# Last chunk's down projection produced in token layout, with the final step split by sequence across the engines

A Trainium2 kernel in raw Bass, reviewed for correctness before it was run.

## The reference

~~~python
import numpy as np
import jax
import jax.numpy as jnp
def _softmax(x, axis=-1):
    return jax.nn.softmax(x, axis=axis)
def _gelu(x):
    return jax.nn.gelu(x, approximate=True)
def _silu(x):
    return jax.nn.silu(x)
def _sigmoid(x):
    return jax.nn.sigmoid(x)
def _layernorm(x, axis=-1, eps=1e-05):
    m = jnp.mean(x, axis=axis, keepdims=True)
    v = jnp.var(x, axis=axis, keepdims=True)
    return (x - m) / jnp.sqrt(v + eps)
def _scatter_add(tgt, idx, src, axis=0):
    return tgt.at[idx].add(src)
def _segment_sum(src, seg, n):
    return jax.ops.segment_sum(src, seg, n)
kernel_name = 'mk_flamingo_gated_d1_seqx_r8_09de60'
def setup_inputs(seed: int=0):
    np.random.seed(seed)
    _w = jnp.asarray
    def _rec_inputs():
        import jax
        import jax.numpy as jnp
        _rk = jax.random.key(seed)
        x = -0.000125 + 0.9999 * jax.random.normal(jax.random.fold_in(_rk, 1), (8, 256, 256), jnp.float32)
        _lenS = 256 - jax.random.randint(jax.random.fold_in(_rk, 7), (8,), 0, max(1, 256 // 4) + 1, jnp.int32)
        _lenS2 = 64 - jax.random.randint(jax.random.fold_in(_rk, 8), (8,), 0, max(1, 64 // 4) + 1, jnp.int32)
        _ctx_2048P = jax.random.normal(jax.random.fold_in(_rk, 11), (8, 16, 256), jnp.float32)
        _ctx_2048c = jax.random.dirichlet(jax.random.fold_in(_rk, 511), 0.3 * jnp.ones((16,), jnp.float32), (8, 64))
        _ctx_2048t = jnp.einsum('bsk,bkd->bsd', _ctx_2048c, _ctx_2048P)
        _ctx_2048t = _ctx_2048t * jax.lax.rsqrt(jnp.mean(jnp.square(_ctx_2048t)) + 1e-12) * 0.953939
        ctx_2048 = 0.00222621 + 0.99962 * (_ctx_2048t + 0.3 * jax.random.normal(jax.random.fold_in(_rk, 611), (8, 64, 256), jnp.float32))
        itok_Sx4_0_63 = jax.random.randint(jax.random.fold_in(_rk, 12), (256, 4), 0, 64, jnp.int32)
        _g = jax.random.normal(jax.random.fold_in(_rk, 9001), (2, 1), jnp.float32)
        _g = jnp.sign(_g) * jnp.maximum(jnp.abs(_g), 1.0) + (_g == 0) * 1.0
        g_xattn = _g[0]
        g_ffn = _g[1]
        return (x, ctx_2048, itok_Sx4_0_63, g_xattn, g_ffn)
    x, ctx_2048, itok_Sx4_0_63, g_xattn, g_ffn = _rec_inputs()
    def _L0_xattn_setup():
        import math
        import jax, jax.numpy as jnp
        import numpy as np
        B, S, D, N, K, TOPK = (4, 512, 256, 64, 4, 2)
        key = jax.random.key(seed)
        k0, k1, k2, k3, k4 = jax.random.split(key, 5)
        token_states = jax.random.normal(k0, (B, S, D), dtype=jnp.float32)
        set_states = jax.random.normal(k1, (B, N, D), dtype=jnp.float32)
        desc_router = jax.random.normal(k2, (N, D), dtype=jnp.float32)
        token_to_sets = jax.random.randint(k3, (S, K), 0, N)
        bound = 1.0 / math.sqrt(D)
        W_q = jax.random.uniform(k4, (D, D), jnp.float32, -bound, bound)
        b_q = jnp.zeros((D,), jnp.float32)
        return {'token_states': token_states, 'set_states': set_states, 'desc_router': desc_router, 'W_q': W_q, 'b_q': b_q, 'token_to_sets': token_to_sets}
    _L0_xattn_all = _L0_xattn_setup()
    _L0_xattn_in = {k: v for k, v in _L0_xattn_all.items() if k in ('desc_router', 'W_q', 'b_q')}
    del _L0_xattn_all
    def _L0_ffn_setup():
        import jax, jax.numpy as jnp
        import numpy as np
        BLOCK_SIZE = 32
        HIDDEN_SIZE = 256
        MLP_DIM = 2048
        NVFP4_LUT = jnp.array([0.0, 0.5, 1.0, 1.5, 2.0, 3.0, 4.0, 6.0, 0.0, -0.5, -1.0, -1.5, -2.0, -3.0, -4.0, -6.0], dtype=jnp.float32)
        def dequant_nvfp4(W_packed, scales, block=BLOCK_SIZE):
            N = W_packed.shape[0]
            low = W_packed & 15
            high = W_packed >> 4 & 15
            idx = jnp.stack([low, high], axis=-1).reshape(N, -1)
            vals = NVFP4_LUT[idx]
            K = vals.shape[1]
            vals = vals.reshape(N, K // block, block) * scales[:, :, None]
            return vals.reshape(N, K)
        key = jax.random.key(seed)
        ks = jax.random.split(key, 7)
        x = jax.random.normal(ks[0], (4, 32, HIDDEN_SIZE), dtype=jnp.float32)
        gate_W_packed = jax.random.randint(ks[1], (MLP_DIM, HIDDEN_SIZE // 2), 0, 32, dtype=jnp.int32)
        gate_scales = jax.random.uniform(ks[2], (MLP_DIM, HIDDEN_SIZE // BLOCK_SIZE), dtype=jnp.float32) * 0.1 + 0.001
        up_W_packed = jax.random.randint(ks[3], (MLP_DIM, HIDDEN_SIZE // 2), 0, 32, dtype=jnp.int32)
        up_scales = jax.random.uniform(ks[4], (MLP_DIM, HIDDEN_SIZE // BLOCK_SIZE), dtype=jnp.float32) * 0.1 + 0.001
        down_W_packed = jax.random.randint(ks[5], (HIDDEN_SIZE, MLP_DIM // 2), 0, 32, dtype=jnp.int32)
        down_scales = jax.random.uniform(ks[6], (HIDDEN_SIZE, MLP_DIM // BLOCK_SIZE), dtype=jnp.float32) * 0.1 + 0.001
        return {'x': x, 'gate_W_packed': gate_W_packed, 'gate_scales': gate_scales, 'up_W_packed': up_W_packed, 'up_scales': up_scales, 'down_W_packed': down_W_packed, 'down_scales': down_scales}
    _L0_ffn_all = _L0_ffn_setup()
    _L0_ffn_in = {k: v for k, v in _L0_ffn_all.items() if k in ('gate_W_packed', 'gate_scales', 'up_W_packed', 'up_scales', 'down_W_packed', 'down_scales')}
    del _L0_ffn_all
    return {'x': x, 'ctx_2048': ctx_2048, 'itok_Sx4_0_63': itok_Sx4_0_63, 'g_xattn': g_xattn, 'g_ffn': g_ffn, 'L0_xattn_desc_router': _L0_xattn_in['desc_router'], 'L0_xattn_W_q': _L0_xattn_in['W_q'], 'L0_xattn_b_q': _L0_xattn_in['b_q'], 'L0_ffn_gate_W_packed': _L0_ffn_in['gate_W_packed'], 'L0_ffn_gate_scales': _L0_ffn_in['gate_scales'], 'L0_ffn_up_W_packed': _L0_ffn_in['up_W_packed'], 'L0_ffn_up_scales': _L0_ffn_in['up_scales'], 'L0_ffn_down_W_packed': _L0_ffn_in['down_W_packed'], 'L0_ffn_down_scales': _L0_ffn_in['down_scales']}
def reference(x, ctx_2048, itok_Sx4_0_63, g_xattn, g_ffn, L0_xattn_desc_router, L0_xattn_W_q, L0_xattn_b_q, L0_ffn_gate_W_packed, L0_ffn_gate_scales, L0_ffn_up_W_packed, L0_ffn_up_scales, L0_ffn_down_W_packed, L0_ffn_down_scales):
    import jax
    import jax.numpy as jnp
    def _L0_xattn_ref(token_states, set_states, desc_router, W_q, b_q, token_to_sets):
        import math
        import jax, jax.numpy as jnp
        import numpy as np
        B, S, D, N, K, TOPK = (4, 512, 256, 64, 4, 2)
        batch, seq_len, d = token_states.shape
        num_sets = set_states.shape[1]
        scale = 1.0 / math.sqrt(d)
        q = jnp.einsum('bsd,ed->bse', token_states, W_q) + b_q
        scores = jnp.einsum('bse,ne->bsn', q, desc_router) * scale
        valid = token_to_sets >= 0
        mask = ((token_to_sets[:, :, None] == jnp.arange(num_sets)[None, None, :]) & valid[:, :, None]).any(axis=1)
        neg_inf = jnp.array(-jnp.inf, scores.dtype)
        scores = jnp.where(mask[None, :, :], scores, neg_inf)
        topk_vals, topk_idx = jax.lax.top_k(scores, TOPK)
        b_i = jnp.arange(batch)[:, None, None]
        s_i = jnp.arange(seq_len)[None, :, None]
        scores = jnp.full_like(scores, neg_inf).at[b_i, s_i, topk_idx].set(topk_vals)
        weights = jax.nn.softmax(scores, axis=-1)
        return jnp.einsum('bsn,bnd->bsd', weights, set_states)
    def _L0_ffn_ref(x, gate_W_packed, gate_scales, up_W_packed, up_scales, down_W_packed, down_scales):
        import jax, jax.numpy as jnp
        import numpy as np
        BLOCK_SIZE = 32
        HIDDEN_SIZE = 256
        MLP_DIM = 2048
        NVFP4_LUT = jnp.array([0.0, 0.5, 1.0, 1.5, 2.0, 3.0, 4.0, 6.0, 0.0, -0.5, -1.0, -1.5, -2.0, -3.0, -4.0, -6.0], dtype=jnp.float32)
        def dequant_nvfp4(W_packed, scales, block=BLOCK_SIZE):
            N = W_packed.shape[0]
            low = W_packed & 15
            high = W_packed >> 4 & 15
            idx = jnp.stack([low, high], axis=-1).reshape(N, -1)
            vals = NVFP4_LUT[idx]
            K = vals.shape[1]
            vals = vals.reshape(N, K // block, block) * scales[:, :, None]
            return vals.reshape(N, K)
        B, S, H = x.shape
        xt = x.reshape(B * S, H)
        Wg = dequant_nvfp4(gate_W_packed, gate_scales)
        Wu = dequant_nvfp4(up_W_packed, up_scales)
        Wd = dequant_nvfp4(down_W_packed, down_scales)
        gate = jnp.einsum('th,nh->tn', xt, Wg)
        up = jnp.einsum('th,nh->tn', xt, Wu)
        gelu = jnp.tanh(0.7978845608028654 * (gate + 0.044715 * gate ** 3)) * gate * 0.5 + gate * 0.5
        inter = gelu * up
        out = jnp.einsum('tn,hn->th', inter, Wd)
        return out.reshape(B, S, H)
    x = x + jnp.tanh(g_xattn[0]) * _L0_xattn_ref(_layernorm(x, axis=-1), ctx_2048, L0_xattn_desc_router, L0_xattn_W_q, L0_xattn_b_q, itok_Sx4_0_63)
    x = x + jnp.tanh(g_ffn[0]) * _L0_ffn_ref(_layernorm(x, axis=-1), L0_ffn_gate_W_packed, L0_ffn_gate_scales, L0_ffn_up_W_packed, L0_ffn_up_scales, L0_ffn_down_W_packed, L0_ffn_down_scales)
    return x
_drawn_inputs = setup_inputs
def setup_inputs(seed=0):
    import zlib
    import numpy as np
    out = dict(_drawn_inputs(seed))
    spreads = {'L0_xattn_b_q': (0.0, 0.1)}
    factors = {}
    for name, (base, spread) in spreads.items():
        noise = np.random.default_rng([zlib.crc32(name.encode()), seed]).standard_normal(out[name].shape)
        drawn = base * np.exp(spread * noise) if base else spread * noise
        out[name] = jnp.asarray(drawn.astype(out[name].dtype))
    for name, factor in factors.items():
        out[name] = (out[name] * factor).astype(out[name].dtype)
    return out
~~~

## The kernel before

This version passed the check below.

Parts that the change does not touch are left out, as marked.

~~~python
from contextlib import ExitStack
import concourse.bass as bass
from concourse import mybir
ALU = mybir.AluOpType
ACT = mybir.ActivationFunctionType
AXIS = mybir.AxisListType
F32 = mybir.dt.float32
F32R = mybir.dt.float32r
BF16 = mybir.dt.bfloat16
I32 = mybir.dt.int32
U32 = mybir.dt.uint32
U8 = mybir.dt.uint8
F8E5 = mybir.dt.float8e5
P = 128
LN_EPS = 1e-5
MASKED = -3.0e38
GELU_CUBIC = 0.044715
GELU_SCALE = 0.7978845608028654
LOW_NIBBLES = 0x0F0F0F0F
CODE_BITS = 0x8E8E8E8E - (1 << 32)
FP4_SHIFT = 16384.0
def build_program(
# ... lines 23 to 38 left out
):
    BATCH, SEQ, D = x.shape
    SETS = ctx_sets.shape[1]
    PICKS = token_sets.shape[1]
    MLP = gate_packed.shape[0]
    KT = D // P
    HALVES = SEQ // P
    CB = 2
    CHUNKS = BATCH // CB
    ST = SEQ
    TOK = CB * ST
    UNITS = MLP // P
    STEPS = CHUNKS * UNITS
    PAIRS = UNITS // 2
    SECTIONS = ((0, 1), (1, 2), (2, 4), (4, 6), (6, 8))
    BLK = 32
    SEGS = 6
    CODES = SEGS * P
    NB = 2 * P // BLK
    GU = 4 * P
    RING = 2
    BANKS = 4
    LAG = 2
    SCORE_SCALE = float(D) ** -0.5
# ... lines 63 to 66 left out
    AT_OUT = (12, 15)
# ... lines 68 to 74 left out
    with ExitStack() as stack:
        def sb(name, shape, dt=F32):
            return stack.enter_context(nc.sbuf_tensor(name, shape, dt))
        def psum(name, shape):
            return stack.enter_context(nc.psum_tensor(name, shape, F32))
        def sem(name):
            return stack.enter_context(nc.semaphore(name))
# ... lines 82 to 193 left out
        probs_turned = sem("probs_turned")
        probs_copied = sem("probs_copied")
        attended = sem("attended")
        x_copied = sem("x_copied")
        shift_2_ready = sem("shift_2_ready")
        var_2_ready = sem("var_2_ready")
        rstd_2_ready = sem("rstd_2_ready")
        normed_ready = sem("normed_ready")
        ln2_turned = sem("ln2_turned")
        xt_hi_ready = sem("xt_hi_ready")
        xt_lo_ready = sem("xt_lo_ready")
        gate_done = sem("gate_done")
        up_done = sem("up_done")
        cubic_done = sem("cubic_done")
        tanh_done = sem("tanh_done")
        squared = sem("squared")
        gated = sem("gated")
        inter_done = sem("inter_done")
        inter_hi = sem("inter_hi")
        inter_lo = sem("inter_lo")
        down_done = sem("down_done")
        acc_copied = sem("acc_copied")
        out_turned = sem("out_turned")
        out_ready = sem("out_ready")
        def next_sequences(c, n, stage):
            begin = seq_begin(c)
            return [(c + 1) * CB + i for i in range(CB) if c + 1 < CHUNKS and n == begin[i] + stage]
        def tile_of(u):
            return 3 * (u // 2) + u % 2
        def down_tile_of(u):
            return 3 * (u // 2) + 2
        def tiles_after_gate(n):
            return [tile_of(n + 2)] if n % 2 == 1 and 1 < n and n + 2 < UNITS else []
        def tiles_after_up(n):
            return ([down_tile_of(2)] if n == 2 else []) + ([tile_of(n + 2)] if n % 2 == 0 and 0 < n and n + 2 < UNITS else [])
        def tiles_after_down(n):
            return [down_tile_of(n + 2)] if n % 2 == 1 and n > 1 and n + 2 < UNITS else []
        BANK, BEFORE, holder = {}, {}, {}
        def place(what, bank):
            BANK[what], BEFORE[what] = bank, holder.get(bank)
            holder[bank] = what
        for what, bank in ((("tile", 0), 3), (("tile", 1), 2), (("tile", 2), 1), (("gate", 0), 0), (("up", 0), 1),
                           (("gate", 1), 2), (("up", 1), 3)):
            place(what, bank)
        placed = 0
        for s in range(2, STEPS):
            first_chunk = s < UNITS
            for what in ([("gate", s)] + [("tile", k) for k in (tiles_after_gate(s) if first_chunk else [])]
                         + [("up", s)] + [("tile", k) for k in (tiles_after_up(s) if first_chunk else [])]
                         + [("tile", k) for k in (tiles_after_down(s) if first_chunk else [])]):
                place(what, placed % BANKS)
                placed += 1
        def bank_of(kind, i):
            if kind == "tile" and i in (3, 4):
                return acc_ps[:, i - 3, :]
            return ring_ps[:, BANK[kind, i], :]
        def normed_bank(b):
            return acc_ps[:, b, :] if b < CB else att_ps[:, b % CB, :]
        block = stack.enter_context(nc.Block())
        @block.sync
        def _(sp):
            def load_x(b0, b1, done):
                sp.dma_start(x_sb[:, b0:b1, :], x_v[:, b0:b1, :]).then_inc(done, 16)
            def load_rows(i, m, queue):
                r0, r1 = SECTIONS[i]
# ... lines 259 to 290 left out
            for b in range(BATCH):
                sp.wait_ge(out_ready, b + 1)
                sp.dma_start(out_v[:, b, :], x_sb[:, b, :]).then_inc(stored, 16)
            sp.wait_ge(stored, 16 * BATCH)
        @block.gpsimd
        def _(pool):
# ... lines 297 to 321 left out
            def scale_rows_of(r, i):
# ... lines 323 to 332 left out
                pool.tensor_tensor(w_nat[:, r % 2, i * GU:(i + 1) * GU].rearrange("p (b k) -> p b k", k=BLK // 2),
                                   codes, s, ALU.mult).then_inc(scaled, 1)
            def scale_down_of(r):
                if r == 0:
# ... lines 337 to 343 left out
                pool.tensor_tensor(w_nat[:, r % 2, 2 * GU:3 * GU].rearrange("p (i b k) -> p i b k", i=2, k=BLK // 2),
                                   codes, s, ALU.mult).then_inc(scaled, 1)
            def low_part(s):
                pool.wait_ge(inter_hi, s + 1)
                if s >= RING:
                    pool.wait_ge(down_done, s - RING + 1)
                pool.tensor_tensor(act_lo[:, s % RING, :], act[:, s % RING, :],
                                   act_hi[:, s % RING, :].bitcast(F32), ALU.subtract).then_inc(inter_lo, 1)
            def down_tile_low(r):
                pool.wait_ge(down_full, r + 1)
                full = w_nat[:, r % 2, 2 * GU:3 * GU].rearrange("p (v w) -> p v w", v=2)
                pool.tensor_tensor(w_lo[:, 2 * r:2 * r + 2, GU:CODES], full,
                                   w_hi[:, 2 * r:2 * r + 2, GU:CODES].bitcast(F32), ALU.subtract).then_inc(down_lo, 1)
            pool.wait_ge(small_loaded, 16)
            pool.tensor_copy(bq_wide[:, :, :], bq_sb[:, :].unsqueeze(2).to_broadcast([P, KT, P])).then_inc(bq_spread, 1)
            pool.wait_ge(mask_made, 1)
            pool.tensor_tensor(hits[:, 0:2], hits[:, 0:2], hits[:, 2:4], ALU.add).then_inc(mask_made, 1)
            pool.wait_ge(mask_made, 2)
            pool.tensor_tensor(allowed[:, :, :], hits[:, 0], hits[:, 1], ALU.add).then_inc(mask_made, 1)
            root_1(0)
            root_1(1)
# ... lines 365 to 369 left out
                scale_rows_of(1, i)
            root_2(1)
            down_tile_low(0)
            scale_down_of(1)
            for i in range(2):
                scale_rows_of(2, i)
            for c in range(CHUNKS):
                for n in range(UNITS):
                    s = c * UNITS + n
                    if s >= 1:
                        low_part(s - 1)
                    for b in next_sequences(c, n, STATS_1):
                        root_1(b)
                    for b in next_sequences(c, n, ADD):
                        root_2(b)
                    if c == 0 and n % 2 == 1 and n > 1 and (n + 3) // 2 < PAIRS:
                        for i in range(2):
                            scale_rows_of((n + 3) // 2, i)
                    if c == 0 and n % 2 == 0 and 2 <= n and n // 2 + 1 < PAIRS:
                        scale_down_of(n // 2 + 1)
                    if c == 0 and n % 2 == 0 and n >= 4:
                        down_tile_low(n // 2)
                    if c == 0 and n == 3:
                        down_tile_low(1)
            low_part(STEPS - 1)
        @block.scalar
        def _(sc):
            sc.dma_start(wq_sb[:, :, :], w_q.rearrange("(k p) d -> p k d", p=P)).then_inc(wq_loaded, 16)
            sc.dma_start(router_sb[:, :], router).then_inc(router_loaded, 16)
            sc.dma_start(packed[:, 0, 0:1, 2 * P:4 * P], packed_rows[1][:, 0:1, :]).then_inc(packed_loaded[0], 16)
            for m in range(2):
                sc.dma_start(scales_sb[:, :, 2 * m:2 * m + 2, :],
                             scale_rows[m].rearrange("p r (v b) -> p r v b", v=2)).then_inc(scales_loaded, 16)
            def compact(r):
                for i, (r0, _) in enumerate(SECTIONS):
                    if r == r0:
                        sc.wait_ge(packed_loaded[i], 16 * 4)
                if r >= 2:
                    sc.wait_ge(unpacked, r - 1)
                sc.activation(code_bytes[:, r % 2, :].bitcast(U8),
                              packed[:, r // 2 % 2, r % 2, :].bitcast(U8).rearrange("p (j b) -> p j b", b=4)[:, :, 0],
                              ACT.Copy).then_inc(compacted, 1)
            def rows_high(u):
                sc.wait_ge(tile_turned, tile_of(u) + 1)
                sc.activation(w_hi[:, u, 0:GU], bank_of("tile", tile_of(u)), ACT.Copy,
                              scale=FP4_SHIFT).then_inc(rows_hi, 1)
            def down_tile_high(r):
                k = 3 * r + 2
                sc.wait_ge(tile_turned, k + 1)
                tile = bank_of("tile", k)
                sc.activation(w_hi[:, 2 * r:2 * r + 2, GU:CODES], tile.rearrange("p (v w) -> p v w", v=2),
                              ACT.Copy, scale=FP4_SHIFT).then_inc(down_hi, 1)
                sc.activation(w_nat[:, r % 2, 2 * GU:3 * GU], tile, ACT.Copy, scale=FP4_SHIFT).then_inc(down_full, 1)
            def tile_high(k):
                r, t = divmod(k, 3)
# ... lines 425 to 428 left out
            def x_t_out(b):
                sc.wait_ge(x_turned, b + 1)
                sc.activation(x_t[:, b % CB, :, :], att_ps[:, b % CB, :].rearrange("p (k t) -> p k t", k=KT), ACT.Copy).then_inc(x_t_copied, 1)
            def lead_out(b):
                sc.wait_ge(lead_ready, b + 1)
                sc.activation(lead_tanh[:, b % CB, :], lead[:, b % CB, :], ACT.Tanh, scale=-0.5).then_inc(lead_tanh_ready, 1)
            def probs_out(b):
                sc.wait_ge(probs_turned, b + 1)
                if b < CB:
                    sc.activation(probs_t[0:SETS, b, :], acc_ps[0:SETS, b, ST:2 * ST], ACT.Copy).then_inc(probs_copied, 1)
                else:
                    sc.activation(probs_t[:, b % CB, 0:P], att_ps[:, b % CB, 0:P], ACT.Copy).then_inc(probs_copied, 1)
            def x_out(b):
                sc.wait_ge(normed_ready, HALVES * (b + 1))
                sc.activation(x_sb[:, b, :], att_ps[:, b % CB, :], ACT.Copy).then_inc(x_copied, 1)
            def normalise(b):
                q = b % CB
# ... lines 446 to 451 left out
            def ln2_high(b):
                sc.wait_ge(ln2_turned, b + 1)
                at = b % CB * ST
                sc.activation(xt_hi[:, b // CB % 2, :, at:at + ST], normed_bank(b).rearrange("p (k t) -> p k t", k=KT),
                              ACT.Copy).then_inc(xt_hi_ready, 1)
            def acc_out(c, slices):
                sc.wait_ge(down_done, UNITS * (c + 1))
                if c > 0:
                    sc.wait_ge(out_turned, CB * c)
                for a in slices:
                    sc.activation(out_t[:, a, :], acc_ps[:, a, :], ACT.Copy, scale=half_gate[:, 2:3]).then_inc(acc_copied, 1)
            def square(s):
                sc.wait_ge(gate_done, s + 1)
                if s >= RING:
                    sc.wait_ge(inter_lo, s - RING + 1)
                sc.activation(act[:, s % RING, :], bank_of("gate", s), ACT.Square).then_inc(squared, 1)
            def tanh(s):
                sc.wait_ge(cubic_done, s + 1)
                sc.activation(act[:, s % RING, :], act[:, s % RING, :], ACT.Tanh,
                              scale=GELU_SCALE * GELU_CUBIC).then_inc(tanh_done, 1)
            def high_part(s):
                sc.wait_ge(inter_done, s + 1)
                if s >= RING:
                    sc.wait_ge(down_done, s - RING + 1)
                sc.activation(act_hi[:, s % RING, :], act[:, s % RING, :], ACT.Copy).then_inc(inter_hi, 1)
            x_t_out(0)
            sc.wait_ge(router_turned, 1)
            sc.activation(router_t[:, :, :], acc_ps[:, 0, 0:KT * SETS].rearrange("p (k n) -> p k n", k=KT),
                          ACT.Copy).then_inc(router_copied, 1)
            sc.wait_ge(score_w_done, 1)
            sc.activation(score_w[:, :, :], acc_ps[:, 1, 0:KT * SETS].rearrange("p (k n) -> p k n", k=KT),
                          ACT.Copy, scale=SCORE_SCALE).then_inc(score_w_copied, 1)
            compact(0)
            sc.wait_ge(down_scales_loaded, 16)
            sc.activation(scales_sb[:, :, 4:6, :].rearrange("p r a b -> p a r b"), down_scales_sb[:, :, :, :],
                          ACT.Copy).then_inc(down_scales_placed, 1)
            sc.wait_ge(gates_loaded, 16 * 2)
            sc.activation(gates[:, :], gates_in[:, :], ACT.Tanh).then_inc(gates_ready, 1)
# ... lines 490 to 509 left out
            for c in range(CHUNKS):
                for n in range(UNITS):
                    s = c * UNITS + n
                    if c == 0 and n > 0:
                        for k in tiles_after_down(n - 1):
                            tile_high(k)
                    if s >= 2:
                        square(s)
                    if c == 0:
                        for k in tiles_after_gate(n):
                            tile_high(k)
                    if s >= 1:
                        high_part(s - 1)
                    for b in next_sequences(c, n, SCORE):
                        x_t_out(b)
                    for b in next_sequences(c, n, PICK):
                        lead_out(b)
                    for b in next_sequences(c, n, ATTEND):
                        probs_out(b)
                    for b in next_sequences(c, n, CENTER):
                        normalise(b)
                    for b in next_sequences(c, n, SPLIT_HI):
                        ln2_high(b)
                    if s >= 2:
                        tanh(s)
                    if c == 0:
                        for k in tiles_after_up(n):
                            tile_high(k)
                    if c == 0 and n % 2 == 1 and (n + 5) // 2 < PAIRS:
                        compact((n + 5) // 2)
                    if c > 0 and n == LAG - 1:
                        acc_out(c - 1, range(KT))
            high_part(STEPS - 1)
            acc_out(CHUNKS - 1, range(KT - 1))
        @block.vector
        def _(dve):
            reached = {}
            def mark(done, ins):
                assert done not in reached
                reached[done] = len(reached) + 1
                ins.then_inc(attn, 1)
            def after(done):
                dve.wait_ge(attn, reached[done])
            def half(b, h):
                return x_sb[:, b, h * D:(h + 1) * D]
            def input_stats(b):
                if b < CB:
                    dve.wait_ge(x_loaded[b], 16)
                elif b == CB:
                    dve.wait_ge(x_next_loaded, 16)
                elif b == 2 * CB:
                    dve.wait_ge(x_rest_loaded, 16)
                for h in range(HALVES):
                    mark(("stats", b, h), dve.bn_stats(stats_1[:, b % CB, h, :], half(b, h)))
            def input_variance(b):
                for h in range(HALVES):
                    after(("stats", b, h))
                    mark(("moments", b, h), dve.bn_aggr(moments_1[:, b % CB, h, :], stats_1[:, b % CB, h, :]))
                after(("moments", b, HALVES - 1))
                dve.tensor_scalar(var_1[:, b % CB, :], moments_1[:, b % CB, :, 1], LN_EPS, None,
                                  ALU.add).then_inc(var_1_ready, 1)
            def read_scores(b):
                q = b % CB
# ... lines 573 to 584 left out
            def find_lead(b):
                q = b % CB
                after(("top8", b))
                dve.tensor_tensor(lead[:, q, :], top8[:, q, :, 1], top8[:, q, :, 0], ALU.subtract).then_inc(lead_ready, 1)
            def find_where(b):
                q = b % CB
# ... lines 591 to 595 left out
            def weigh(b):
# ... lines 597 to 599 left out
                dve.tensor_scalar(w_first[:, q, :], lead_tanh[:, q, :], 1.0, half_gate[:, 0:1],
                                  ALU.add, ALU.mult).then_inc(weighed, 1)
            def spread(b):
                q = b % CB
# ... lines 604 to 611 left out
                after(("first", b))
                dve.tensor_tensor(probs[:, q, :, :], first[:, q, :, :], second[:, q, :, :], ALU.add).then_inc(probs_ready, 1)
            def add_attention(b):
                dve.wait_ge(attended, b + 1)
# ... lines 616 to 626 left out
            def update_variance(b):
# ... lines 628 to 631 left out
                after(("moments_2", b, HALVES - 1))
                dve.tensor_scalar(var_2[:, q, :], moments_2[:, q, :, 1], LN_EPS, None, ALU.add).then_inc(var_2_ready, 1)
            def normalise(b):
                q = b % CB
                dve.wait_ge(rstd_2_ready, b + 1)
                for h in range(HALVES):
                    dve.tensor_scalar(normed[:, q, h, :].rearrange("p (i j) -> p i j", i=2),
                                      att_ps[:, q, h * D:(h + 1) * D].rearrange("p (j i) -> p i j", i=2),
                                      moments_2[:, q, h, 0:1], rstd_2[:, q, h:h + 1],
                                      ALU.subtract, ALU.mult).then_inc(normed_ready, 1)
            def find_shift(b):
                q = b % CB
                dve.wait_ge(rstd_2_ready, b + 1)
                dve.scalar_tensor_tensor(shift_2[:, q, :], moments_2[:, q, :, 0], -1.0, rstd_2[:, q, :],
                                         ALU.mult, ALU.mult).then_inc(shift_2_ready, 1)
            def ln2_low(b):
                dve.wait_ge(xt_hi_ready, b + 1)
                at = b % CB * ST
                dve.tensor_tensor(xt_lo[:, b // CB % 2, :, at:at + ST],
                                  normed_bank(b).rearrange("p (k t) -> p k t", k=KT),
                                  xt_hi[:, b // CB % 2, :, at:at + ST].bitcast(F32), ALU.subtract).then_inc(xt_lo_ready, 1)
            def add_output(b):
                dve.wait_ge(out_turned, b + 1)
                dve.tensor_tensor(x_sb[:, b, :], att_ps[:, b % CB, :], x_sb[:, b, :], ALU.add).then_inc(out_ready, 1)
            def unpack(r, stage):
                both = nibbles[:, :, :].rearrange("p i w -> p (i w)")
# ... lines 658 to 675 left out
            def rows_low(u):
                dve.wait_ge(rows_hi, u + 1)
                dve.scalar_tensor_tensor(w_lo[:, u, 0:GU], bank_of("tile", tile_of(u)), FP4_SHIFT,
                                         w_hi[:, u, 0:GU].bitcast(F32), ALU.mult, ALU.subtract).then_inc(rows_lo, 1)
            def rows_of(tiles):
                return [2 * (k // 3) + k % 3 for k in tiles if k % 3 < 2]
            def cubic(s):
                dve.wait_ge(squared, s + 1)
                a = act[:, s % RING, :]
                dve.scalar_tensor_tensor(a, a, 1.0 / GELU_CUBIC, bank_of("gate", s), ALU.add,
                                         ALU.mult).then_inc(cubic_done, 1)
            def gated_of(s):
                dve.wait_ge(tanh_done, s + 1)
                a = act[:, s % RING, :]
                dve.scalar_tensor_tensor(a, a, 1.0, bank_of("gate", s), ALU.add, ALU.mult).then_inc(gated, 1)
            def inter_of(s):
                dve.wait_ge(up_done, s + 1)
                dve.wait_ge(gated, s + 1)
                a = act[:, s % RING, :]
                dve.tensor_tensor(a, a, bank_of("up", s), ALU.mult).then_inc(inter_done, 1)
            dve.wait_ge(wq_loaded, 16)
            mark("wq_mean", dve.tensor_reduce(wq_mean[:, :], wq_sb[:, :, :], AXIS.X, ALU.add))
# ... lines 698 to 700 left out
            for e in range(KT):
                dve.tensor_scalar(wq_sb[:, e, :], wq_sb[:, e, :], wq_mean_neg[:, e:e + 1], None,
                                  ALU.add).then_inc(wq_centered, 1)
            dve.wait_ge(iota_made, 1)
            dve.wait_ge(tokens_loaded, 16)
# ... lines 706 to 714 left out
            dve.wait_ge(mask_made, 3)
            dve.tensor_scalar(allowed[:, :, :], allowed[:, :, :], 0.5, MASKED, ALU.is_lt, ALU.mult).then_inc(mask_made, 1)
            dve.wait_ge(mask_made, 4)
            dve.wait_ge(bias_done, 1)
# ... lines 719 to 764 left out
            for c in range(CHUNKS):
                for n in range(UNITS):
                    s = c * UNITS + n
                    for b in next_sequences(c, n, SPLIT_LO):
                        ln2_low(b)
# ... lines 770 to 772 left out
                        update_variance(b)
                    for b in next_sequences(c, n, CENTER):
                        find_shift(b)
                    for b in next_sequences(c, n, STATS_1):
                        input_stats(b)
                        input_variance(b)
                    for b in next_sequences(c, n, PICK):
                        read_scores(b)
                        find_top(b)
                        find_lead(b)
                    for b in next_sequences(c, n, WEIGH):
                        find_where(b)
                        weigh(b)
                        spread(b)
                    if c == 0 and n % 2 == 0 and n > 0 and n // 2 + 2 < PAIRS:
                        for stage in range(3):
                            unpack(n // 2 + 2, stage)
                    if s >= 2:
                        cubic(s)
                    if c == 0:
                        for u in rows_of(tiles_after_gate(n)):
                            rows_low(u)
                    if s >= 2:
                        gated_of(s)
                        inter_of(s)
                    if c == 0:
                        for u in rows_of(tiles_after_up(n)):
                            rows_low(u)
                    if c > 0 and n in AT_OUT:
                        add_output((c - 1) * CB + AT_OUT.index(n))
            dve.wait_ge(down_done, STEPS)
            dve.wait_ge(out_turned, CB * (CHUNKS - 1))
            dve.tensor_scalar(out_t[:, KT - 1, :], acc_ps[:, KT - 1, :], half_gate[:, 2:3], None,
                              ALU.mult).then_inc(acc_copied, 1)
            for b in range((CHUNKS - 1) * CB, BATCH):
                add_output(b)
        @block.tensor
        def _(pe):
            def warm(times):
                for _ in range(times):
                    pe.matmul(ring_ps[:, 0, 0:2 * P], warm_src[:, 0:P], warm_src[:, :], start=True, stop=True)
            def turn_router():
                pe.wait_ge(router_loaded, 16)
                for k in range(KT):
                    i = pe.transpose(acc_ps[:, 0, k * SETS:(k + 1) * SETS], router_sb[:, k * P:(k + 1) * P],
                                     ident[0:SETS, 0:SETS])
                i.then_inc(router_turned, 1)
            def fold_router():
                pe.wait_ge(router_copied, 1)
                pe.wait_ge(wq_centered, KT)
                for k in range(KT):
                    for e in range(KT):
                        i = pe.matmul(acc_ps[:, 1, k * SETS:(k + 1) * SETS], wq_sb[:, e, k * P:(k + 1) * P],
                                      router_t[:, e, :], start=(e == 0), stop=(e == KT - 1))
                i.then_inc(score_w_done, 1)
            def fold_bias():
                pe.wait_ge(bq_spread, 1)
                for e in range(KT):
                    i = pe.matmul(acc_ps[:, 0, KT * SETS:(KT + 1) * SETS], bq_wide[:, e, :], router_t[:, e, :],
                                  start=(e == 0), stop=(e == KT - 1))
                i.then_inc(bias_done, 1)
            def turn_x(b):
                if b == 0:
                    pe.wait_ge(ident_made, 2)
                if b < CB:
                    pe.wait_ge(x_loaded[b], 16)
                else:
                    if b == CB:
                        pe.wait_ge(x_next_loaded, 16)
# ... lines 842 to 847 left out
                    if b >= 3 * CB:
                        pe.wait_ge(out_ready, b - 3 * CB + 1)
                for h in range(HALVES):
                    for k in range(KT):
# ... lines 852 to 886 left out
            def attend(b):
# ... lines 888 to 892 left out
                if b >= 3 * CB:
                    pe.wait_ge(out_ready, (b // CB - 2) * CB)
                for h in range(HALVES):
                    sets = slice(h * SETS, (h + 1) * SETS)
# ... lines 897 to 905 left out
            def bank_free(kind, i):
# ... lines 907 to 910 left out
                if what == "gate":
                    pe.wait_ge(gated, j + 1)
                elif what == "up":
                    pe.wait_ge(inter_done, j + 1)
                elif j % 3 < 2:
                    pe.wait_ge(rows_lo, 2 * (j // 3) + j % 3 + 1)
                else:
                    pe.wait_ge(down_full, j // 3 + 1)
            def turn_tile(k):
                r, t = divmod(k, 3)
                pe.wait_ge(scaled, 3 * r + (2 if t < 2 else 3))
                bank_free("tile", k)
                for o in range(4):
# ... lines 924 to 929 left out
                i.then_inc(tile_turned, 1)
            def project(c, n, m, into, tok=slice(0, TOK)):
                first, last = True, (KT - 1, 2)
                for k in range(KT):
# ... lines 934 to 938 left out
            def gate(s):
                c, n = divmod(s, UNITS)
                if c == 0:
                    pe.wait_ge(rows_lo, n + 1)
                elif n == 0:
                    pe.wait_ge(xt_lo_ready, CB * (c + 1))
                bank_free("gate", s)
                project(c, n, 0, bank_of("gate", s)).then_inc(gate_done, 1)
            def up(s):
                c, n = divmod(s, UNITS)
                bank_free("up", s)
                project(c, n, 1, bank_of("up", s)).then_inc(up_done, 1)
            def down(s):
                c, n = divmod(s, UNITS)
                pe.wait_ge(inter_hi, s + 1)
                if c == 0:
                    pe.wait_ge(down_lo, n // 2 + 1)
                if s == 0:
                    pe.wait_ge(rows_lo, 4)
                if n == 0 and c > 0:
                    pe.wait_ge(acc_copied, KT * c)
                for part in range(3):
                    if part == 2:
                        pe.wait_ge(inter_lo, s + 1)
                    for a in range(KT):
                        wt = w_lo if part == 1 else w_hi
                        h = act_lo[:, s % RING, :] if part == 2 else act_hi[:, s % RING, :]
                        i = pe.matmul(acc_ps[:, a, :], wt[:, n, GU + a * P:GU + (a + 1) * P], h,
                                      start=(n == 0 and part == 0), stop=(n == UNITS - 1 and part == 2))
                i.then_inc(down_done, 1)
            def turn_output(b):
                pe.wait_ge(acc_copied, KT * (b // CB + 1))
                if b // CB + 2 < CHUNKS:
                    pe.wait_ge(xt_lo_ready, b + 2 * CB + 1)
                    pe.wait_ge(var_2_ready, (b // CB + 3) * CB)
                if b >= (CHUNKS - 1) * CB:
                    pe.wait_ge(out_ready, b - CB + 1)
                for h in range(HALVES):
                    for a in range(KT):
                        at = h * D + a * P
                        t = (b % CB * HALVES + h) * P
                        i = pe.transpose(att_ps[:, b % CB, at:at + P], out_t[:, a, t:t + P], ident[:, :])
                i.then_inc(out_turned, 1)
            pe.wait_ge(warm_made, 1)
            warm(14)
            turn_x(0)
            turn_router()
            fold_router()
            fold_bias()
            score(0)
            turn_x(1)
            add_x(0)
            score(1)
            warm(8)
            turn_probs(0)
            attend_first(0)
            add_x(1)
            turn_tile(0)
            turn_tile(1)
            turn_normed(0)
            turn_probs(1)
            attend_first(1)
            turn_tile(2)
            first_half, second_half = slice(0, ST), slice(ST, TOK)
            pe.wait_ge(xt_lo_ready, 1)
            for kind, u in (("gate", 0), ("up", 0), ("gate", 1)):
                if kind == "gate":
                    pe.wait_ge(rows_lo, u + 1)
                bank_free(kind, u)
                project(0, u, 0 if kind == "gate" else 1, bank_of(kind, u), first_half)
            turn_normed(1)
            turn_tile(3)
            pe.wait_ge(xt_lo_ready, 2)
            for kind, u, done in (("gate", 0, gate_done), ("up", 0, up_done), ("gate", 1, gate_done)):
                project(0, u, 0 if kind == "gate" else 1, bank_of(kind, u), second_half).then_inc(done, 1)
            turn_tile(4)
            up(1)
            for c in range(CHUNKS):
                for n in range(UNITS):
                    s = c * UNITS + n
                    if s >= 2:
                        gate(s)
                    if c == 0:
                        for k in tiles_after_gate(n):
                            turn_tile(k)
                    if s >= 2:
                        up(s)
                    if c == 0 and n >= 2:
                        for k in tiles_after_up(n):
                            turn_tile(k)
                    if s >= LAG:
                        down(s - LAG)
                    for b in next_sequences(c, n, STATS_1):
                        turn_x(b)
                    for b in next_sequences(c, n, SCORE):
                        score(b)
                    for b in next_sequences(c, n, WEIGH):
                        turn_probs(b)
                    for b in next_sequences(c, n, ATTEND):
                        attend(b)
                    for b in next_sequences(c, n, CENTER):
                        turn_normed(b)
                    if c == 0:
                        for k in tiles_after_down(n):
                            turn_tile(k)
                    if c > 0 and n in AT_OUT:
                        turn_output((c - 1) * CB + AT_OUT.index(n))
            for s in range(STEPS - LAG, STEPS):
                down(s)
            for b in range((CHUNKS - 1) * CB, BATCH):
                turn_output(b)
_INS = ["x", "ctx_2048", "itok_Sx4_0_63", "g_xattn", "g_ffn", "L0_xattn_desc_router", "L0_xattn_W_q", "L0_xattn_b_q",
        "L0_ffn_gate_W_packed", "L0_ffn_gate_scales", "L0_ffn_up_W_packed", "L0_ffn_up_scales",
        "L0_ffn_down_W_packed", "L0_ffn_down_scales"]
_OUTS = [((8, 256, 256), "float32")]
def kernel(**inputs):
    import numpy as _np
    import concourse.bacc as _bacc
    from concourse import mybir as _mybir
    from concourse.bass_utils import run_bass_kernel_spmd as _run
    nc = _bacc.Bacc("TRN2", target_bir_lowering=False, num_devices=1)
    arrays, args = {}, []
    for name in _INS:
        a = _np.ascontiguousarray(inputs[name])
        arrays[f"in_{name}_dram"] = a
        args.append(nc.dram_tensor(f"in_{name}_dram", a.shape, _mybir.dt.from_np(a.dtype), kind="ExternalInput").ap())
    for i, (shape, dtype) in enumerate(_OUTS):
        dt = _mybir.dt.from_np(_np.dtype(dtype))
        args.append(nc.dram_tensor(f"out_{i}_dram", shape, dt, kind="ExternalOutput").ap())
    build_program(nc, *args)
    r = _run(nc, [arrays], core_ids=[0])
    got = tuple(r.results[0][f"out_{i}_dram"] for i in range(len(_OUTS)))
    return got[0]
~~~

## The change

For the last chunk, the down projection swaps its matmul operands so that `acc_ps` holds tokens on partitions. The final copy to `out_t`, the transposes and the separate add then collapse into one `scalar_tensor_tensor` per sequence. The last step is also cut into two sequence halves, so the vector, scalar and tensor engines overlap at the tail. The low part of that step moves from GpSimd to the faster vector engine, and a new semaphore `last_down` releases each sequence's output as soon as its bank is complete.

~~~diff
--- before.py
+++ after.py
@@ -214,8 +214,9 @@
         down_done = sem("down_done")
         acc_copied = sem("acc_copied")
         out_turned = sem("out_turned")
         out_ready = sem("out_ready")
+        last_down = sem("last_down")
         def next_sequences(c, n, stage):
             begin = seq_begin(c)
             return [(c + 1) * CB + i for i in range(CB) if c + 1 < CHUNKS and n == begin[i] + stage]
         def tile_of(u):
@@ -390,9 +391,8 @@
                     if c == 0 and n % 2 == 0 and n >= 4:
                         down_tile_low(n // 2)
                     if c == 0 and n == 3:
                         down_tile_low(1)
-            low_part(STEPS - 1)
         @block.scalar
         def _(sc):
             sc.dma_start(wq_sb[:, :, :], w_q.rearrange("(k p) d -> p k d", p=P)).then_inc(wq_loaded, 16)
             sc.dma_start(router_sb[:, :], router).then_inc(router_loaded, 16)
@@ -538,10 +538,14 @@
                     if c == 0 and n % 2 == 1 and (n + 5) // 2 < PAIRS:
                         compact((n + 5) // 2)
                     if c > 0 and n == LAG - 1:
                         acc_out(c - 1, range(KT))
-            high_part(STEPS - 1)
-            acc_out(CHUNKS - 1, range(KT - 1))
+            s = STEPS - 1
+            sc.wait_ge(down_done, s - RING + 1)
+            for i in range(CB):
+                sc.wait_ge(inter_done, s + 1 + i)
+                half = slice(i * ST, (i + 1) * ST)
+                sc.activation(act_hi[:, s % RING, half], act[:, s % RING, half], ACT.Copy).then_inc(inter_hi, 1)
         @block.vector
         def _(dve):
             reached = {}
             def mark(done, ins):
@@ -793,20 +797,33 @@
                         for u in rows_of(tiles_after_gate(n)):
                             rows_low(u)
                     if s >= 2:
                         gated_of(s)
+                    if 2 <= s < STEPS - 1:
                         inter_of(s)
                     if c == 0:
                         for u in rows_of(tiles_after_up(n)):
                             rows_low(u)
                     if c > 0 and n in AT_OUT:
                         add_output((c - 1) * CB + AT_OUT.index(n))
-            dve.wait_ge(down_done, STEPS)
-            dve.wait_ge(out_turned, CB * (CHUNKS - 1))
-            dve.tensor_scalar(out_t[:, KT - 1, :], acc_ps[:, KT - 1, :], half_gate[:, 2:3], None,
-                              ALU.mult).then_inc(acc_copied, 1)
-            for b in range((CHUNKS - 1) * CB, BATCH):
-                add_output(b)
+            s = STEPS - 1
+            dve.wait_ge(up_done, s + 1)
+            dve.wait_ge(gated, s + 1)
+            for i in range(CB):
+                half = slice(i * ST, (i + 1) * ST)
+                dve.tensor_tensor(act[:, s % RING, half], act[:, s % RING, half], bank_of("up", s)[:, half],
+                                  ALU.mult).then_inc(inter_done, 1)
+            dve.wait_ge(down_done, s - RING + 1)
+            for i in range(CB):
+                half = slice(i * ST, (i + 1) * ST)
+                dve.wait_ge(inter_hi, s + 1 + i)
+                dve.tensor_tensor(act_lo[:, s % RING, half], act[:, s % RING, half],
+                                  act_hi[:, s % RING, half].bitcast(F32), ALU.subtract).then_inc(inter_lo, 1)
+            for i in range(CB):
+                b = (CHUNKS - 1) * CB + i
+                dve.wait_ge(last_down, i + 1)
+                dve.scalar_tensor_tensor(x_sb[:, b, :], acc_ps[:, i, :], half_gate[:, 2:3], x_sb[:, b, :],
+                                         ALU.mult, ALU.add).then_inc(out_ready, 1)
         @block.tensor
         def _(pe):
             def warm(times):
                 for _ in range(times):
@@ -965,15 +982,39 @@
                         h = act_lo[:, s % RING, :] if part == 2 else act_hi[:, s % RING, :]
                         i = pe.matmul(acc_ps[:, a, :], wt[:, n, GU + a * P:GU + (a + 1) * P], h,
                                       start=(n == 0 and part == 0), stop=(n == UNITS - 1 and part == 2))
                 i.then_inc(down_done, 1)
+            def down_turned(s, seqs, parts):
+                n = s % UNITS
+                for part in parts:
+                    for i in seqs:
+                        for h in range(HALVES):
+                            t = (i * HALVES + h) * P
+                            lhs = act_lo if part == 2 else act_hi
+                            wt = w_lo if part == 1 else w_hi
+                            ins = pe.matmul(acc_ps[:, i, h * D:(h + 1) * D], lhs[:, s % RING, t:t + P], wt[:, n, GU:CODES],
+                                            start=(n == 0 and part == 0 and h == 0),
+                                            stop=(n == UNITS - 1 and part == 2 and h == HALVES - 1))
+                return ins
+            def down_last_chunk(s):
+                pe.wait_ge(inter_hi, s + 1)
+                if s % UNITS == 0:
+                    pe.wait_ge(acc_copied, KT * (CHUNKS - 1))
+                down_turned(s, range(CB), (0, 1))
+                pe.wait_ge(inter_lo, s + 1)
+                down_turned(s, range(CB), (2,)).then_inc(down_done, 1)
+            def down_last_step():
+                s = STEPS - 1
+                for i in range(CB):
+                    pe.wait_ge(inter_hi, s + 1 + i)
+                    down_turned(s, (i,), (0, 1))
+                    pe.wait_ge(inter_lo, s + 1 + i)
+                    down_turned(s, (i,), (2,)).then_inc(last_down, 1)
             def turn_output(b):
                 pe.wait_ge(acc_copied, KT * (b // CB + 1))
                 if b // CB + 2 < CHUNKS:
                     pe.wait_ge(xt_lo_ready, b + 2 * CB + 1)
                     pe.wait_ge(var_2_ready, (b // CB + 3) * CB)
-                if b >= (CHUNKS - 1) * CB:
-                    pe.wait_ge(out_ready, b - CB + 1)
                 for h in range(HALVES):
                     for a in range(KT):
                         at = h * D + a * P
                         t = (b % CB * HALVES + h) * P
@@ -1025,10 +1066,12 @@
                         up(s)
                     if c == 0 and n >= 2:
                         for k in tiles_after_up(n):
                             turn_tile(k)
-                    if s >= LAG:
+                    if LAG <= s < (CHUNKS - 1) * UNITS + LAG:
                         down(s - LAG)
+                    elif s >= LAG:
+                        down_last_chunk(s - LAG)
                     for b in next_sequences(c, n, STATS_1):
                         turn_x(b)
                     for b in next_sequences(c, n, SCORE):
                         score(b)
@@ -1042,12 +1085,11 @@
                         for k in tiles_after_down(n):
                             turn_tile(k)
                     if c > 0 and n in AT_OUT:
                         turn_output((c - 1) * CB + AT_OUT.index(n))
-            for s in range(STEPS - LAG, STEPS):
-                down(s)
-            for b in range((CHUNKS - 1) * CB, BATCH):
-                turn_output(b)
+            for s in range(STEPS - LAG, STEPS - 1):
+                down_last_chunk(s)
+            down_last_step()
 _INS = ["x", "ctx_2048", "itok_Sx4_0_63", "g_xattn", "g_ffn", "L0_xattn_desc_router", "L0_xattn_W_q", "L0_xattn_b_q",
         "L0_ffn_gate_W_packed", "L0_ffn_gate_scales", "L0_ffn_up_W_packed", "L0_ffn_up_scales",
         "L0_ffn_down_W_packed", "L0_ffn_down_scales"]
 _OUTS = [((8, 256, 256), "float32")]
~~~

## The check

The check is the build for the chip, then a run in the instruction-level simulator with its race detector on. The run must end, and the outputs must be finite and agree with the reference within bounds. The ways it can end:

A. it passes
B. a data race: two accesses to the same memory (SBUF, PSUM or DRAM) that nothing orders, a PSUM bank conflict among them
C. a semaphore race: a wait that different increments can meet, or an increment or clear that is not ordered with a wait and can change what the wait sees
D. deadlock or hang: instructions wait on each other for ever, whether the build finds the cycle, the simulator stops, or the run times out
E. NaN or inf turns up in an output or on the way
F. wrong values: finite, but they differ from the reference by more than the check allows
G. a read of memory that was never written or still holds another tile's data, or an access out of bounds
H. the build refuses the kernel: no space, an operand or instruction that the hardware rules do not allow, or a check of the builder such as low-precision accumulation
I. the chip stops the program with an error

## The review, before the run

Sizes: CHUNKS=4, UNITS=16, STEPS=64, CB=2, KT=2, RING=2, LAG=2. The tail step is s=63, in ring slot 1.

**`inter_lo`, the least trusted place.** It now has two producers.
- GpSimd runs `low_part(0..62)`, which gives 63 increments. The vector tail adds two more with `.then_inc(inter_lo, 1)`.
- PE waits for 63 in `down_last_chunk(62)`, then for 64 and 65 in `down_last_step`.
- These thresholds are sound only if GpSimd's 63rd increment precedes both vector increments.
- Before its increments, the vector tail waits on `up_done` 64, `gated` 64, `down_done` 62 and `inter_hi` 64.
- `down_done` 62 means step 61 is finished, which implies only `inter_lo` 62.
- `inter_hi` 64 comes from ScalarE, whose `square(63)` also waited only for `inter_lo` 62.
- `bank_free` for gate and up waits on `gated`, `inter_done`, `rows_lo` or `down_full`, and none of these involves `low_part(62)`.
- Nothing therefore orders `low_part(62)` before the vector increments. With GpSimd late, the vector engine's first increment takes the count from 62 to 63. PE would then read `act_lo[:, 0]` for step 62 before it is written.
- Likely timing hides this. GpSimd needs one 512-column subtract, while the other path needs tanh, gated, a half product, a half copy and a half subtract. A checker of ordering should still object.
- The old tail also had two engines incrementing `acc_copied`, but its consumer waited for the full total of 8. Here 63 and 64 are partial counts of 65. A wait on `down_done` 63, or a separate semaphore, would close the gap.

**Other counts.**
- - `inter_done`: 63 before the tail, then 64 and 65, all by the vector engine. ScalarE waits 64+i. Safe.
- `inter_hi`: 63, then 64 and 65, all by ScalarE. The vector engine and PE wait 64+i. Safe.
- `down_done`: ends at 63. The largest remaining wait shown is 62. Safe.
- `acc_copied`: ends at 6. `down_last_chunk(48)` and `turn_output(4)`/`turn_output(5)` wait for 6. Safe.
- `out_ready`: six from `add_output`, two from the tail. SP waits for 8. Safe.
- `last_down`: two increments by PE, waited as 1 and 2. Safe.

**Ring reuse.**
- Slot 1 of `act_hi` and `act_lo` was last read by step 61's down, and both tail writers wait for `down_done` 62.
- GpSimd's reads of slot 1 in `low_part(61)` are covered by `square(63)` waiting for `inter_lo` 62.
- The vector engine's re-read of `act` passes through `inter_done` and `inter_hi`.

**Deadlock.** `add_output(5)` now precedes the product of step 63. Its `turn_output(5)` follows only gate(63), up(63) and down(61), so no cycle forms. The tail chain inter, high, low, down, output is acyclic.

**PSUM flags.** The start flag is set only for part 0, h=0, n=0. The Trainium skill's PSUM page says such a matmul clears the written bits over the whole 2 KiB bank. The first h=1 matmul therefore overwrites and later ones accumulate. Each sequence has its own bank, so reading `acc_ps[:, 0, :]` while PE fills bank 1 does not collide.

**Layout.** `acc_ps[p, i, h*D + w]` takes token `(i*HALVES+h)*P + p` and hidden column w. This equals what `turn_output` built at `h*D + a*P`. The operand pairs hi·hi, hi·w_lo and lo·w_hi are unchanged. `half_gate[:, 2:3]` already scaled every hidden partition by the one scalar gate, so it should be uniform across partitions.

**Operands.** The output instruction has one PSUM input and one SBUF input. The moving width is 256 and the output has 128 partitions, both legal. The local `half = slice(...)` shadows the helper `half(b, h)` only after its last call.

**x_sb.** Chunk 3's earlier writes precede the tail add, through the vector engine's own waits.

Chances: A 13%, B 11%, C 67%, D 2%, E 1%, F 2%, G 1%, H 2%, I 1%.

Forecast: C

## The result

The version failed with a semaphore race.

~~~text
SemaphoreRace: DVE (I-2074) increments semaphore 173:inter_lo from 63 to 64 and is not ordered after PE (I-4039)'s wait for it >= 63, which can be met by Pool (I-412) (incremented it to 63) and also by this update: on hardware the wait may pass after either.
~~~

## The repair

A later version passed the same check. Against the failing version:

~~~diff
--- before.py
+++ after.py
@@ -210,18 +210,19 @@
         gated = sem("gated")
         inter_done = sem("inter_done")
         inter_hi = sem("inter_hi")
         inter_lo = sem("inter_lo")
         down_done = sem("down_done")
         acc_copied = sem("acc_copied")
         out_turned = sem("out_turned")
         out_ready = sem("out_ready")
         last_down = sem("last_down")
+        last_lo = sem("last_lo")
         def next_sequences(c, n, stage):
             begin = seq_begin(c)
             return [(c + 1) * CB + i for i in range(CB) if c + 1 < CHUNKS and n == begin[i] + stage]
         def tile_of(u):
             return 3 * (u // 2) + u % 2
         def down_tile_of(u):
             return 3 * (u // 2) + 2
         def tiles_after_gate(n):
             return [tile_of(n + 2)] if n % 2 == 1 and 1 < n and n + 2 < UNITS else []
@@ -811,19 +812,19 @@
             for i in range(CB):
                 half = slice(i * ST, (i + 1) * ST)
                 dve.tensor_tensor(act[:, s % RING, half], act[:, s % RING, half], bank_of("up", s)[:, half],
                                   ALU.mult).then_inc(inter_done, 1)
             dve.wait_ge(down_done, s - RING + 1)
             for i in range(CB):
                 half = slice(i * ST, (i + 1) * ST)
                 dve.wait_ge(inter_hi, s + 1 + i)
                 dve.tensor_tensor(act_lo[:, s % RING, half], act[:, s % RING, half],
-                                  act_hi[:, s % RING, half].bitcast(F32), ALU.subtract).then_inc(inter_lo, 1)
+                                  act_hi[:, s % RING, half].bitcast(F32), ALU.subtract).then_inc(last_lo, 1)
             for i in range(CB):
                 b = (CHUNKS - 1) * CB + i
                 dve.wait_ge(last_down, i + 1)
                 dve.scalar_tensor_tensor(x_sb[:, b, :], acc_ps[:, i, :], half_gate[:, 2:3], x_sb[:, b, :],
                                          ALU.mult, ALU.add).then_inc(out_ready, 1)
         @block.tensor
         def _(pe):
             def warm(times):
                 for _ in range(times):
@@ -1001,19 +1002,19 @@
                     pe.wait_ge(acc_copied, KT * (CHUNKS - 1))
                 down_turned(s, range(CB), (0, 1))
                 pe.wait_ge(inter_lo, s + 1)
                 down_turned(s, range(CB), (2,)).then_inc(down_done, 1)
             def down_last_step():
                 s = STEPS - 1
                 for i in range(CB):
                     pe.wait_ge(inter_hi, s + 1 + i)
                     down_turned(s, (i,), (0, 1))
-                    pe.wait_ge(inter_lo, s + 1 + i)
+                    pe.wait_ge(last_lo, i + 1)
                     down_turned(s, (i,), (2,)).then_inc(last_down, 1)
             def turn_output(b):
                 pe.wait_ge(acc_copied, KT * (b // CB + 1))
                 if b // CB + 2 < CHUNKS:
                     pe.wait_ge(xt_lo_ready, b + 2 * CB + 1)
                     pe.wait_ge(var_2_ready, (b // CB + 3) * CB)
                 for h in range(HALVES):
                     for a in range(KT):
                         at = h * D + a * P
~~~

## Which parts matter

Each of these was run through the same check:

- only the part of the repair at lines 219 to 219 (from `def next_sequences(c, n, stage):`) of the failing version: failed with a semaphore race, as before
- the repair without its part at lines 820 to 820 (from `act_hi[:, s % RING, half].bitcast(F32), ALU.subtract).then_inc(inter_l`) of the failing version: failed with a semaphore race, as before
- the repair without its part at lines 1010 to 1010 (from `pe.wait_ge(inter_lo, s + 1 + i)`) of the failing version: deadlocked ("DeadlockException: Deadlock detected! / simulate(): machine quiescent with 23 timeline(s) still parked — deadlock: /   core 0 I-2078: parked on SemWait { wait: SyncWait { sync_type: semaphore, id: 178, ant_name: Some("last_down"), wait_mode: sem_ge_imm, wait_value: Some(1), wait_reg: None }, receive_overhead_ns: 7 }")

## Why

**The fault.** In the failing version `inter_lo` has two producers. GpSimd runs `low_part(s - 1)` for s = 1 to 63, which is `low_part(0)` to `low_part(62)`, or 63 increments. The vector tail then adds two more, one per sequence half, with `.then_inc(inter_lo, 1)`.

PE waits on this one counter for three values at the end. `down_last_chunk(62)` executes `pe.wait_ge(inter_lo, s + 1)`, which is 63. `down_last_step` executes `pe.wait_ge(inter_lo, s + 1 + i)`, which is 64 and then 65. The wait for 63 is meant to say that GpSimd has written `act_lo[:, 0]` for step 62. A counter does not say who raised it.

**Nothing orders GpSimd's 63rd increment before the vector engine's.** Before its first increment the vector engine waits for `up_done` 64, `gated` 64, `down_done` 62 and `inter_hi` 64.
- `down_done` 62 is given by `down_last_chunk(61)`, whose wait on `inter_lo` was for 62.
- The wait of `square(63)` on ScalarE on `inter_lo` was also for 62.
- None of the four requires `low_part(62)` to have finished, or PE to have passed its wait for 63.

If GpSimd is late, the vector engine's first increment moves the count from 62 to 63 and PE's wait passes. PE then reads slot 0 of `act_lo` for step 62 while GpSimd may not have written it.

**The message.** In the run GpSimd came first: the tool says Pool "incremented it to 63" and DVE moved it "from 63 to 64". By the count above that DVE update is the first half, i = 0, and the wait for 63 is the one in `down_last_chunk(62)`. The tool objects to the missing order, since "on hardware the wait may pass after either".

**The repair.** The vector engine now increments a new semaphore, `last_lo`, to 1 and 2, and `down_last_step` waits for 1 and 2 on it. `inter_lo` is back to one producer and ends at 63, so 63 can only mean `low_part(62)`. This is a cure: every value PE waits for on `inter_lo` and `last_lo` now names one write, and the wait for 63 again rules out the early read of `act_lo[:, 0]`.

**The runs of parts.**
- The declaration of `last_lo` alone fails as before.
- Without the change of the vector increment, the race remains, because the vector engine still raises `inter_lo`. PE would also wait on a `last_lo` that nobody raises, but the race is reported.
- Without the change of PE's wait, the run deadlocks. In code order, PE in `down_last_step` reaches `pe.wait_ge(inter_lo, s + 1 + i)`, for 64, before the matmuls that carry `.then_inc(last_down, 1)`. The vector engine does both subtractions, raising `last_lo`, and then reaches `dve.wait_ge(last_down, i + 1)`. It waits for PE, and PE waits for a 64th increment that no instruction makes. The parked wait in the message is that `last_down` wait for 1.

So the two edits belong together, and the declaration only serves them.

**Not involved.** The operand swap in `down_turned`, its start flags, `last_down`, the halves of `inter_done` and `inter_hi`, and the dropped `acc_copied` tail are unchanged in the version that passes. `inter_hi` and `inter_done` also rise by halves, but each has a single producing engine.

**Not settled.** The message names one pair only; whether the waits for 64 and 65 would also be reported is not shown. Making the vector engine wait for `down_done` 63 before its subtractions should also give the missing order, at the cost of overlap (not run).

## On a chip

It could do harm: if `low_part(62)` is late, PE can read old or half-written bytes of `act_lo[:, 0]`, and the `act_lo` part of step 62's product is then wrong, with nothing in the code to report it. That rests on the code and on the tool's words "on hardware the wait may pass after either"; the Trainium skill's architecture page likewise states that engines run in parallel and synchronise only through semaphores. How often it would happen is not shown, and in the simulated run GpSimd came first.

## The review in hindsight

The review was right in both letter and mechanism. The deciding step was to list the vector tail's waits in front of its increments and ask what they imply about `inter_lo`: "`down_done` 62 means step 61 is finished, which implies only `inter_lo` 62", with the same result for `square(63)`. That left nothing between `low_part(62)` and the vector engine, so the wait for 63 had two possible causes, which is what the tool printed.

It also separated this counter from `inter_hi` and `inter_done`, which rise by halves too but have one producer each, and from the old two-producer `acc_copied`, whose final consumer waited for the full total. Of its two suggested cures, a separate semaphore is the one that was run and passed; the wait on `down_done` 63 was not run. No real flaw shows in the parts that the runs test.

## What to carry to other kernels

When work moves from one engine to another, check every semaphore it increments: a counter that gains a second producer no longer says by itself whose write a partial count stands for. For each wait below the final total, ask whether the new producer's increment could meet it, and find the wait that puts that increment after all the old producer's increments which the consumer's wait counts, or after the consumer's wait. If there is none, give the new producer its own semaphore and move its increments and the matching waits together; moving only the increment deadlocked here, and moving only the wait left the race.
